# A change to a kernel

A Trainium2 kernel in raw Bass. Each change is traced through the code before it is run; then its result is given, and at the end why.

## The inputs

From the reference program:

~~~python
kernel_name = 'mk_adj_preln_d2_adj_r2_da2dc6'
_drawn_inputs = setup_inputs
def setup_inputs(seed: int=0):
    np.random.seed(seed)
    _w = jnp.asarray
    def _rec_inputs():
        import jax
        import jax.numpy as jnp
        _gk = jax.random.key(seed)
        x = -0.0002037 + 1 * jax.random.normal(jax.random.fold_in(_gk, 1), (5000, 128), jnp.float32)
        _a = jax.random.bernoulli(jax.random.fold_in(_gk, 2), 0.0004, (5000, 5000))
        _a = jnp.logical_or(_a, jnp.swapaxes(_a, -1, -2))
        _a = jnp.logical_or(_a, jnp.eye(5000, dtype=bool))
        _af = _a.astype(jnp.float32)
        adj = _af
        return (x, adj)
    x, adj = _rec_inputs()
    def _L0_gnn_setup():
        import jax, jax.numpy as jnp
        import numpy as np
        N = 5000
        F = 128
        C = 16
        AL = 0.1
        EPS = 1e-12
        key = jax.random.key(seed)
        k1, k2, k3, k4 = jax.random.split(key, 4)
        A = (jax.random.uniform(k1, (N, N)) > 0.99).astype(jnp.float32)
        x = jax.random.normal(k2, (N, F), dtype=jnp.float32)
        h0 = jax.random.normal(k3, (N, F), dtype=jnp.float32)
        labels = jax.random.randint(k4, (N,), 0, C)
        y = jax.nn.one_hot(labels, C, dtype=jnp.float32)
        return {'input': x, 'A': A, 'h0': h0, 'y': y}
    _L0_gnn_all = _L0_gnn_setup()
    _L0_gnn_in = {k: v for k, v in _L0_gnn_all.items() if k in ('h0', 'y')}
    del _L0_gnn_all
    def _L1_gnn_setup():
        import jax, jax.numpy as jnp
        import numpy as np
        N = 5000
        NFEAT = 128
        NHID = 128
        key = jax.random.key(seed)
        k1, k2, k3, k4 = jax.random.split(key, 4)
        x = jax.random.normal(k1, (N, NFEAT), dtype=jnp.float32)
        adj = jax.random.uniform(k2, (N, N), dtype=jnp.float32)
        stdv = 1.0 / np.sqrt(NHID)
        weight = jax.random.uniform(k3, (2 * NFEAT, NHID), dtype=jnp.float32, minval=-stdv, maxval=stdv)
        bias = jax.random.uniform(k4, (NHID,), dtype=jnp.float32, minval=-stdv, maxval=stdv)
        return {'x': x, 'adj': adj, 'weight': weight, 'bias': bias}
    _L1_gnn_all = _L1_gnn_setup()
    _L1_gnn_in = {k: v for k, v in _L1_gnn_all.items() if k in ('weight', 'bias')}
    del _L1_gnn_all
    return {'x': x, 'adj': adj, 'L0_gnn_h0': _L0_gnn_in['h0'], 'L0_gnn_y': _L0_gnn_in['y'], 'L1_gnn_weight': _L1_gnn_in['weight'], 'L1_gnn_bias': _L1_gnn_in['bias']}
def setup_inputs(seed=0):
    import zlib
    import numpy as np
    out = dict(_drawn_inputs(seed))
    spreads = {}
    factors = {'L1_gnn_bias': 3.172}
    for name, (base, spread) in spreads.items():
        noise = np.random.default_rng([zlib.crc32(name.encode()), seed]).standard_normal(out[name].shape)
        drawn = base * np.exp(spread * noise) if base else spread * noise
        out[name] = jnp.asarray(drawn.astype(out[name].dtype))
    for name, factor in factors.items():
        out[name] = (out[name] * factor).astype(out[name].dtype)
    return out
~~~

## The kernel

This version passes the check below. Parts that the changes do not touch are left out, as marked.

~~~python
from contextlib import ExitStack
import concourse.bass as bass
from concourse import mybir
F32 = mybir.dt.float32
F16 = mybir.dt.float16
BF16 = mybir.dt.bfloat16
F8 = mybir.dt.float8e4
U8 = mybir.dt.uint8
U32 = mybir.dt.uint32
I32 = mybir.dt.int32
ALU = mybir.AluOpType
ACT = mybir.ActivationFunctionType
AX = mybir.AxisListType
P = 128
LN_EPS = 1e-5
L1_EPS = 1e-12
ALPHA = 0.1
def binary_path(nc, x, adj, h0, y, weight, bias, out, unfit):
    N, F = x.shape
    C = y.shape[1]
    FULL = N // P
    REST = N - FULL * P
    TILES = FULL + 1
    SIDE = 4
    WIDE = SIDE * P
    STRIPS = TILES // SIDE
    LAST = STRIPS - 1
    CHUNK = 8
    CHUNKS = TILES // CHUNK
    HALF = CHUNK * P // 2
    BANKS = 4
    MASKS = 4
    SLOTS = 8
    LAG = 3
    EXTRA = 3
    BY_SCALAR = (0, 5)
    AT_NORM, AT_TOTAL, AT_MEAN, AT_SQUARE = 5, (14, 16, 17, 18), 19, (21, 23, 25, 26)
    AT_ROOT, AT_INVERT, AT_RELU, AT_HIGH = 28, 30, (32, 34, 35, 37), 38
    SUM = 2 * F + 1
    SCALE = 4096.0
    OTHER = 2.0 ** -12
    ROUND = 1.5 * 2.0 ** 23
    X_PIECES = 4
    PIECE = TILES // X_PIECES
    KEPT = 2
    ROUNDS = (LAST - 1) // KEPT
    def nodes_of(t):
        return P if t < FULL else REST
    def parts(s):
        return [nodes_of(SIDE * s + a) if isinstance(s, int) else P for a in range(SIDE)]
    def wide(s):
        return sum(parts(s))
    ctx = ExitStack()
    with ctx:
        def sb(name, shape, dt=F32):
            return ctx.enter_context(nc.sbuf_tensor(name, shape, dt))
        def bank(name):
            return ctx.enter_context(nc.psum_tensor(name, [P, WIDE], F32))
        def sem(name):
            return ctx.enter_context(nc.semaphore(name))
        raw = sb("raw", [P, CHUNKS, SIDE, CHUNK * P])
        first = sb("first", [P, TILES, SUM], F16)
        second = sb("second", [P, TILES, 2 * F], F16)
        nodes = sb("nodes", [P, TILES, F])
        kept = sb("kept", [P, TILES, WIDE], F8)
        kept_last = sb("kept_last", [P, TILES, wide(LAST)], F8)
        label_row = sb("label_row", [P, TILES * P], BF16)
        mask = sb("mask", [P, MASKS, WIDE], BF16)
        masked = sb("masked", [P, SLOTS, WIDE], F8)
        sums = sb("sums", [P, SIDE, SUM])
        label = sb("label", [P, TILES])
        stats = sb("stats", [P, TILES, 6])
        mean2 = sb("mean2", [P, TILES])
        variance = sb("variance", [P, TILES])
        total = sb("total", [P, SIDE])
        less_mean = sb("less_mean", [P, SIDE])
        apart = sb("apart", [P, TILES])
        spread = sb("spread", [P, TILES])
        gain = sb("gain", [P, TILES])
        offset = sb("offset", [P, TILES])
        scaled = sb("scaled", [P, 2, WIDE])
        norm = sb("norm", [P, SIDE])
        some = sb("some", [P, TILES])
        equal = sb("equal", [P, TILES])
        some_all = sb("some_all", [P, STRIPS, TILES])
        equal_all = sb("equal_all", [P, STRIPS, TILES])
        ident = sb("ident", [P, P])
        one = sb("one", [P, 1])
# ... lines 89 to 93 left out
        real = sb("real", [P, 1])
        def support_bank(q, k):
            return turn_ps[BANKS - 1] if first_of(q) else sum_ps[k]
        kept_dram = nc.dram_tensor("kept_dram", [STRIPS, P, TILES, WIDE], U8, kind="Internal").ap()
        h0_stage = second[:, :, :].bitcast(F32)
        spare = raw[:, :, :, :].rearrange("p c a f -> p (c a f)")[:, KEPT * TILES * WIDE // 4:]
        own, own_t, support_t, partial, result = (spare[:, k * WIDE:(k + 1) * WIDE] for k in range(5))
        inner, outer = (spare[:, k * WIDE:k * WIDE + STRIPS * TILES] for k in (5, 6))
        kept_slots = raw[:, :, :, :].rearrange("p c a f -> p (c a f)").bitcast(F8)
        start = kept_last[:, 0:FULL, :].rearrange("p t i -> p (t i)")
        at = 0
        def at_start(width, dt, size):
            nonlocal at
            at += width * size
            return start[:, at - width * size:at].bitcast(dt)
        def by_class(ap):
            return ap.rearrange("p (t c) -> p t c", c=C)
        labels, hot = (by_class(at_start(TILES * C, F32, 4)) for _ in range(2))
        ones = at_start(P, F32, 4)
# ... lines 113 to 116 left out
        again_labels, again_hot, zeros = (by_class(spare[:, k * WIDE:k * WIDE + TILES * C]) for k in (7, 9, 11))
        def kept_slot(k):
            return kept_slots[:, k * TILES * WIDE:(k + 1) * TILES * WIDE].rearrange("p (t i) -> p t i", i=WIDE)
        turn_ps = [bank(f"turn_ps{i}") for i in range(BANKS)]
        sum_ps = [bank(f"sum_ps{i}") for i in range(SIDE)]
        constants = sem("constants")
        CONSTANTS = 18
# ... lines 124 to 129 left out
        spilled = [sem(f"spilled{c}") for c in range(CHUNKS)]
        kept_in = [sem(f"kept_in{k}") for k in range(KEPT)]
        labelled = sem("labelled")
        warmed = sem("warmed")
# ... lines 134 to 144 left out
        high_ready = sem("high_ready")
        split = sem("split")
        joined = sem("joined")
        turned = sem("turned")
# ... lines 149 to 152 left out
        counted = sem("counted")
        sums_copied = sem("sums_copied")
        norm_ready = sem("norm_ready")
        x1_ready = sem("x1_ready")
# ... lines 157 to 161 left out
        operands = sem("operands")
        supported = sem("supported")
        product = sem("product")
        result_ready = sem("result_ready")
# ... lines 166 to 173 left out
        def by_tile(ap):
            return ap[0:FULL * P, :].rearrange("(t p) f -> p t f", p=P)
        def over_strips(eng, body, stop=LAST):
            body(0)
            with eng.Fori(1, stop) as s:
                body(s)
            for s in range(stop, STRIPS):
                body(s)
        def over_strips2(eng, body, after_first=None):
            body(LAST, 0, 0, KEPT + 1)
            if after_first:
                after_first()
            body(LAST - 1, 1, 0, KEPT)
            with eng.Fori(0, ROUNDS) as r:
                for k in range(KEPT):
                    body(r * KEPT + k, r * KEPT + (k + 2), r, k)
        def first_of(s):
            return isinstance(s, int) and s == 0
        def pieces(s, exact):
            if exact and isinstance(s, int) and s == LAST:
                return [(P, slice(SIDE * s, FULL), 0, SIDE - 1), (REST, slice(FULL, TILES), SIDE - 1, 1)]
            return [(P, bass.ds(s * SIDE, SIDE), 0, SIDE)]
        def combine(vector, link, k):
            a, m, u, st = apart[:, 0:k], mean2[:, 0:k], variance[:, 0:k], stats[:, 0:k, :]
            vector.tensor_tensor(m, st[:, :, 1], st[:, :, 4], ALU.add)
            vector.tensor_tensor(u, st[:, :, 2], st[:, :, 5], ALU.add)
            link(vector.tensor_tensor(a, st[:, :, 1], st[:, :, 4], ALU.subtract))
            link(vector.tensor_tensor(a, a, a, ALU.mult))
            link(vector.tensor_scalar(a, a, 0.25 * F, None, ALU.mult))
            vector.tensor_tensor(u, u, a, ALU.add).then_inc(varied, 1)
        def flat(ap):
            return ap[:, :, :].rearrange("p s t -> p (s t)")
        def chunk_columns(c):
            return c * CHUNK * P, min(N, (c + 1) * CHUNK * P)
        with nc.Block() as block:
            @block.sync
            def _(sp):
# ... lines 211 to 218 left out
                def load(s, c):
                    lo, hi = chunk_columns(c)
                    full = sum(n == P for n in parts(s))
                    sp.dma_start(raw[:, c, 0:full, 0:hi - lo],
                                 adj[bass.ds(s * WIDE, full * P), lo:hi].rearrange("(a p) f -> p a f", p=P)
                                 ).then_inc(raw_in[c], 16)
                    if full < SIDE:
                        sp.dma_start(raw[0:REST, c, full, 0:hi - lo], adj[FULL * P:N, lo:hi]).then_inc(raw_in[c], 16)
                for cols, loaded in ((slice(0, HALF), raw_start), (slice(HALF, CHUNK * P), raw_in[0])):
                    sp.dma_start(raw[:, 0, :, cols], adj[0:WIDE, cols].rearrange("(a p) f -> p a f", p=P)
                                 ).then_inc(loaded, 16)
# ... lines 230 to 235 left out
                def strip(s):
                    for c in range(CHUNKS):
                        sp.wait_ge(turned, s * TILES + (c + 1) * CHUNK)
                        if not isinstance(s, int) or s < LAST:
                            load(s + 1, c)
                        if not isinstance(s, int) or s < LAST - 1:
                            sp.wait_ge(kept_ready, s * TILES + (c + 1) * CHUNK)
                            sp.sem_inc(passed["sp"], 1)
                            sp.dma_start(kept_dram[bass.ds(s, 1), :, c * CHUNK:(c + 1) * CHUNK, :]
                                         .rearrange("s p t i -> p (s t) i"),
                                         kept[:, c * CHUNK:(c + 1) * CHUNK, :].bitcast(U8)).then_inc(spilled[c], 16)
                over_strips(sp, strip, LAST - 1)
                for c in range(CHUNKS):
                    sp.wait_ge(spilled[c], 16 * (LAST - 1))
                def fetch(s, k):
                    sp.dma_start(kept_slot(k).bitcast(U8), kept_dram[bass.ds(s, 1), :, :, :].rearrange("s p t i -> p (s t) i")
                                 ).then_inc(kept_in[k], 16)
                sp.dma_start(w[:, :, :], weight.rearrange("(k p) n -> p k n", p=F)).then_inc(w_loaded, 16)
                sp.dma_start(b_all[:, :], bias.rearrange("(o n) -> o n", o=1).to_broadcast([P, F])
                             ).then_inc(w_loaded, 16)
                for k in range(KEPT):
                    fetch(k, k)
                sp.wait_ge(spare_cleared, 2)
# ... lines 259 to 265 left out
                def store(s):
                    sp.dma_start(out[bass.ds(s * WIDE, WIDE), :].rearrange("(a p) f -> p a f", p=P),
                                 result[:, :].rearrange("p (a f) -> p a f", f=F)).then_inc(stored, 16)
                sp.wait_ge(result_ready, 2)
                store(LAST - 1)
                def again(r, more):
                    for k in range(KEPT):
                        s = r * KEPT + k
                        sp.wait_ge(result_ready, s + 3)
                        store(s)
                        if more:
                            fetch(s + KEPT, k)
                with sp.Fori(0, ROUNDS - 1) as r:
                    again(r, True)
                again(ROUNDS - 1, False)
                sp.wait_ge(stored, 16 * (LAST + 2))
            @block.tensor
            def _(pe):
                pe.wait_ge(constants, CONSTANTS)
                pe.wait_ge(labelled, 1)
                nc.tensor.transpose(turn_ps[0][0:TILES, 0:P], label[:, :], ident[:, :]).then_inc(label_turned, 1)
                pe.wait_ge(label_turn_copied, 1)
                for g in range(STRIPS):
                    if g >= SIDE:
                        pe.wait_ge(label_rows, g - SIDE + 1)
                    for a in range(SIDE):
                        t = g * SIDE + a
                        last = nc.tensor.matmul(sum_ps[g % SIDE][:, a * P:(a + 1) * P],
                                                ident16[:, t:t + 1].to_broadcast([TILES, P]), label_t[:, :],
                                                start=True, stop=True)
                    last.then_inc(spread_out, 1)
                pe.wait_ge(label_rows, STRIPS)
                pe.sem_inc(summed, SLOTS)
                def turn(s, j):
                    c = j // CHUNK
                    if first_of(s) and j < HALF // P:
                        if j == 0:
                            pe.wait_ge(raw_start, 16)
                    elif j % CHUNK == (HALF // P if first_of(s) and c == 0 else 0):
                        pe.wait_ge(raw_in[c], s * 16 + (16 if not isinstance(s, int) or s < LAST else 32))
                    pe.wait_ge(masked_ready, s * TILES + (j + 1))
                    col = (j % CHUNK) * P
                    for a, n in enumerate(parts(s)):
                        last = nc.tensor.transpose(turn_ps[j % BANKS][0:nodes_of(j), a * P:a * P + n],
                                                   raw[0:n, c, a, col:col + nodes_of(j)], ident[0:n, 0:n])
                    last.then_inc(turned, 1)
                def multiply(s, j):
                    pe.wait_ge(masked_ready, s * TILES + (j + 1 + BANKS))
                    if j % SIDE == 0 and isinstance(s, int) and s == 0:
                        pe.wait_ge(split, j // SIDE + 1)
                    pe.sem_inc(passed["pe"], 1)
                    for a, n in enumerate(parts(s)):
                        if j == 0 and not first_of(s):
                            pe.wait_ge(sums_copied, (s - 1) * SIDE + (a + 1))
                            pe.sem_inc(passed["pe"], 1)
                        last = nc.tensor.matmul(sum_ps[a][0:n, 0:SUM], masked[:, j % SLOTS, a * P:a * P + n],
                                                first[:, j, :], start=j == 0, stop=j == TILES - 1)
                    last.then_inc(summed, 1)
                for j in range(LAG):
                    turn(0, j)
                def strip(s):
                    for j in range(TILES):
                        if j == 0:
                            for i in range(LAG, LAG + EXTRA):
                                turn(s, i)
                        if EXTRA <= j < TILES - LAG:
                            turn(s, j + LAG)
                        elif j >= TILES - LAG and (not isinstance(s, int) or s < LAST):
                            turn(s + 1, j + LAG - TILES)
                        multiply(s, j)
                over_strips(pe, strip, LAST - 1)
                def turn_own(q):
                    pe.wait_ge(own_joined, q + 1)
                    pe.sem_inc(passed["pe"], 1)
                    for a in range(SIDE):
                        last = nc.tensor.transpose(turn_ps[0][:, a * P:(a + 1) * P], own[:, a * P:(a + 1) * P], ident[:, :])
                    last.then_inc(own_turned, 1)
                def multiply_own(q):
                    pe.wait_ge(operands, q * 2 + 1)
                    if first_of(q):
                        pe.wait_ge(w_loaded, 32)
                    else:
                        pe.wait_ge(product_read, q)
                    pe.sem_inc(passed["pe"], 1)
                    for a in range(SIDE):
                        last = nc.tensor.matmul(turn_ps[1][:, a * F:(a + 1) * F], own_t[:, a * P:(a + 1) * P],
                                                w[:, 0, :], start=True, stop=True)
                    last.then_inc(product, 1)
                def finish(q):
                    pe.wait_ge(operands, q * 2 + 2)
                    pe.sem_inc(passed["pe"], 1)
                    for a in range(SIDE):
                        last = nc.tensor.matmul(turn_ps[2][:, a * F:(a + 1) * F], support_t[:, a * P:(a + 1) * P],
                                                w[:, 1, :], start=True, stop=True)
                    last.then_inc(product, 1)
                def strip2(s, q, r, k):
                    if not isinstance(q, int):
                        pe.wait_ge(kept_in[k], r * 16 + 16)
                        pe.sem_inc(passed["pe"], 1)
                    src = kept_last if first_of(q) else kept if isinstance(q, int) else kept_slot(k)
                    for j in range(TILES):
                        if first_of(q) and j % SIDE == 0:
                            pe.wait_ge(split, STRIPS + j // SIDE + 1)
                        for part in range(2):
                            last = nc.tensor.matmul(support_bank(q, k)[:, 0:wide(s)], second[:, j, part * F:(part + 1) * F],
                                                    src[:, j, 0:wide(s)],
                                                    start=j == 0 and part == 0, stop=j == TILES - 1 and part == 1)
                        if not first_of(q):
                            if j == SIDE:
                                finish(q - 1)
                            if j == CHUNK:
                                turn_own(q)
                            if j == 2 * CHUNK:
                                multiply_own(q)
                    last.then_inc(supported, 1)
                    if first_of(q):
                        turn_own(q)
                        multiply_own(q)
                over_strips2(pe, strip2)
                finish(STRIPS - 1)
                pe.wait_ge(bad_ready, 1)
                nc.tensor.matmul(turn_ps[3][0:1, 0:1], bad[:, 3:4], one[:, :],
                                 start=True, stop=True).then_inc(bad_summed, 1)
            @block.scalar
            def _(act):
                act.wait_ge(constants, CONSTANTS)
                nc.scalar.activation(tiny[:, :], eps[:, :], ACT.Sqrt, bias=eps[:]).then_inc(warmed, 1)
                act.wait_ge(warmed, 1)
                act.wait_ge(label_turned, 1)
                nc.scalar.activation(label_t[:, :], turn_ps[0][0:TILES, 0:P], ACT.Copy).then_inc(label_turn_copied, 1)
                for g in range(STRIPS):
                    act.wait_ge(spread_out, g + 1)
                    nc.scalar.activation(label_row[:, g * WIDE:(g + 1) * WIDE], sum_ps[g % SIDE][:, :],
                                         ACT.Copy).then_inc(label_rows, 1)
                act.wait_ge(varied, 1)
                nc.scalar.activation(spread[:, :], variance[:, :], ACT.Sqrt, bias=eps[:],
                                     scale=1.0 / (F * SCALE ** 2)).then_inc(rooted, 1)
                def rectify(index, buffer, s, tiles, layer):
                    if layer == 1:
                        act.wait_ge(inverted, 1)
                        if index >= 2:
                            act.wait_ge(split, index - 1)
                    else:
                        act.wait_ge(inverted, s + 2)
                        act.wait_ge(split, index)
                    act.sem_inc(passed["act"], 1)
                    for a in tiles:
                        k = s * SIDE + a if layer == 1 else a
                        last = nc.scalar.activation(scaled[:, buffer, a * F:(a + 1) * F], nodes[:, s * SIDE + a, :],
                                                    ACT.Relu, bias=offset[:, k:k + 1], scale=gain[:, k:k + 1])
                    if SIDE - 1 in tiles:
                        last.then_inc(rectified, 1)
                def rectify_centred(index, buffer, order):
                    act.wait_ge(centred, order + 1)
                    nc.scalar.activation(scaled[:, buffer, :], scaled[:, buffer, :], ACT.Relu).then_inc(rectified, 1)
                def keep_high(index, buffer, target, s):
                    act.wait_ge(rectified, index + 1)
                    act.sem_inc(passed["act"], 1)
                    for rows, tiles, lo, n in pieces(s, target is second):
                        last = nc.scalar.activation(target[0:rows, tiles, 0:F],
                                                    scaled[0:rows, buffer, lo * F:(lo + n) * F]
                                                    .rearrange("p (a f) -> p a f", f=F), ACT.Copy)
                    last.then_inc(high_ready, 1)
                def add_up(s, tiles):
                    act.wait_ge(x1_ready, s + 2)
                    act.wait_ge(split, s + STRIPS)
                    act.sem_inc(passed["act"], 1)
                    for a in tiles:
                        last = nc.scalar.activation(scaled[:, 0, a * F:(a + 1) * F], nodes[:, s * SIDE + a, :], ACT.Copy,
                                                    accum_out=total[:, a:a + 1])
                    if SIDE - 1 in tiles:
                        last.then_inc(totalled, 1)
                def add_squares(s, tiles):
                    act.wait_ge(mean_ready, s + 1)
                    act.sem_inc(passed["act"], 1)
                    for a in tiles:
                        last = nc.scalar.activation(scaled[:, 0, a * F:(a + 1) * F], nodes[:, s * SIDE + a, :], ACT.Square,
                                                    bias=less_mean[:, a:a + 1], accum_out=variance[:, a:a + 1])
                    if SIDE - 1 in tiles:
                        last.then_inc(varied, 1)
                def copy_sums(s, tiles):
                    act.wait_ge(summed, (s + 1) * TILES + SLOTS)
                    act.wait_ge(x1_ready, s + 1)
                    act.sem_inc(passed["act"], 1)
                    for a in tiles:
                        n = parts(s)[a]
                        nc.scalar.activation(sums[0:n, a, :], sum_ps[a][0:n, 0:SUM], ACT.Copy).then_inc(sums_copied, 1)
                def strip(s):
                    for j in range(TILES):
                        if j % CHUNK == 0:
                            act.wait_ge(counted, s * CHUNKS + (j // CHUNK + 1))
                            if not first_of(s) and not (isinstance(s, int) and s == LAST):
                                act.wait_ge(spilled[j // CHUNK], s * 16)
                        act.wait_ge(turned, s * TILES + (j + 1))
                        act.sem_inc(passed["act"], 1)
                        r = nodes_of(j)
                        target = kept_last if isinstance(s, int) and s == LAST else kept
                        nc.scalar.activation(target[0:r, j, 0:wide(s)], turn_ps[j % BANKS][0:r, 0:wide(s)].bitcast(U32),
                                             ACT.Sign, accum_out=some[0:r, j:j + 1],
                                             saturate=False).then_inc(kept_ready, 1)
                        if first_of(s):
                            if j == 0:
                                rectify(0, 0, 0, range(SIDE), 1)
                                keep_high(0, 0, first, 0)
                            k = j // SIDE + 1
                            if k in BY_SCALAR:
                                rectify(k, k % 2, k, [j % SIDE], 1)
                            elif k < STRIPS and j % SIDE == 1:
                                rectify_centred(k, k % 2, [i for i in range(STRIPS) if i not in BY_SCALAR].index(k))
                            if k < STRIPS and j % SIDE == SIDE - 1:
                                keep_high(k, k % 2, first, k)
                        else:
                            if j in (2, 3):
                                copy_sums(s - 1, range((j - 2) * SIDE // 2, (j - 1) * SIDE // 2))
# ... lines 480 to 487 left out
                            if j in AT_RELU:
                                rectify(s + (STRIPS - 1), 0, s - 1, [AT_RELU.index(j)], 2)
                            if j == AT_HIGH:
                                keep_high(s + (STRIPS - 1), 0, second, s - 1)
                over_strips(act, strip)
                copy_sums(LAST, range(SIDE))
                add_up(LAST, range(SIDE))
                add_squares(LAST, range(SIDE))
                act.wait_ge(varied, STRIPS + 1)
                nc.scalar.activation(spread[:, 0:SIDE], variance[:, 0:SIDE], ACT.Sqrt, bias=eps[:],
                                     scale=1.0 / (F * SCALE ** 2)).then_inc(rooted, 1)
                rectify(2 * STRIPS - 1, 0, LAST, range(SIDE), 2)
                keep_high(2 * STRIPS - 1, 0, second, LAST)
                def strip2(s, q, r, k):
                    act.wait_ge(own_turned, q + 1)
                    nc.scalar.activation(own_t[:, :], turn_ps[0][:, :], ACT.Copy, scale=1.0 / SCALE).then_inc(operands, 1)
                    act.wait_ge(supported, q + 1)
                    nc.scalar.activation(support_t[:, 0:wide(s)], support_bank(q, k)[:, 0:wide(s)], ACT.Copy,
                                         scale=1.0 / SCALE).then_inc(operands, 1)
                over_strips2(act, strip2)
            @block.vector
            def _(v):
                done = [0]
                def link(instruction):
                    done[0] += 1
                    instruction.then_inc(vector_steps, 1)
                    v.wait_ge(vector_steps, done[0])
# ... lines 515 to 523 left out
                for k in range(X_PIECES):
                    v.wait_ge(x_loaded[k], 32 if k == X_PIECES - 1 else 16)
                    for t in range(k * PIECE, (k + 1) * PIECE):
                        last = nc.vector.bn_stats(stats[:, t, :], nodes[:, t, :])
                link(last)
                combine(nc.vector, link, TILES)
                def invert(link, k):
                    link(nc.vector.reciprocal(gain[:, 0:k], spread[:, 0:k]))
                    nc.vector.scalar_tensor_tensor(out=offset[:, 0:k], in0=mean2[:, 0:k], scalar=-0.5, in1=gain[:, 0:k],
                                                   op0=ALU.mult, op1=ALU.mult).then_inc(inverted, 1)
# ... lines 534 to 536 left out
                LINKS = 2
                def make_mask(s, j):
                    nc.vector.tensor_scalar(mask[:, j % MASKS, :], label_row[:, bass.ds(s * WIDE, WIDE)],
                                            label[:, j:j + 1], OTHER, ALU.is_equal, ALU.max).then_inc(mask_made, 1)
                def norms(s, link):
                    v.wait_ge(sums_copied, (s + 1) * SIDE)
                    link(nc.vector.tensor_scalar(norm[:, :], sums[:, :, SUM - 1], L1_EPS, SCALE / (1.0 - ALPHA),
                                                 ALU.max, ALU.mult))
                    nc.vector.reciprocal(norm[:, :], norm[:, :]).then_inc(norm_ready, 1)
                def means(s):
                    v.wait_ge(totalled, s + 1)
                    nc.vector.tensor_scalar(less_mean[:, :], total[:, :], -1.0 / F, None, ALU.mult).then_inc(mean_ready, 1)
                def reinvert(s, link):
                    v.wait_ge(rooted, s + 2)
                    link(nc.vector.reciprocal(gain[:, 0:SIDE], spread[:, 0:SIDE]))
                    nc.vector.tensor_tensor(offset[:, 0:SIDE], less_mean[:, :], gain[:, 0:SIDE], ALU.mult
                                            ).then_inc(inverted, 1)
                v.wait_ge(label_rows, STRIPS)
                make_mask(0, 0)
                def strip(s):
                    step = [0]
                    def link(instruction):
                        step[0] += 1
                        instruction.then_inc(vector_steps, 1)
                        v.wait_ge(vector_steps, (s - 1) * LINKS + (before + step[0]))
                    for j in range(TILES):
                        if j % CHUNK == 0:
                            v.wait_ge(counted, s * CHUNKS + (j // CHUNK + 1))
                        v.wait_ge(kept_ready, s * TILES + (j + 1))
                        v.wait_ge(summed, s * TILES + (j + 1))
# ... lines 567 to 590 left out
                def strip2(s, q, r, k):
                    def each(f):
                        for piece in pieces(s, True):
                            last = f(*piece)
                        return last
                    def cols(ap, rows, lo, n):
                        return ap[0:rows, lo * F:(lo + n) * F].rearrange("p (a f) -> p a f", f=F)
                    if not first_of(q):
                        v.wait_ge(result_ready, q)
                    v.wait_ge(product, q * 2 + 1)
                    each(lambda rows, tiles, lo, n: nc.vector.tensor_tensor(
                        cols(partial, rows, lo, n), cols(turn_ps[1], rows, lo, n),
                        b_all[0:rows, :].unsqueeze(1).to_broadcast([rows, n, F]), ALU.add)).then_inc(added, 1)
                    v.wait_ge(added, q * 2 + 1)
                    v.wait_ge(product, q * 2 + 2)
                    each(lambda rows, tiles, lo, n: nc.vector.tensor_tensor(
                        cols(partial, rows, lo, n), cols(partial, rows, lo, n), cols(turn_ps[2], rows, lo, n),
                        ALU.add)).then_inc(added, 1)
                    v.wait_ge(added, q * 2 + 2)
                    v.sem_inc(product_read, 1)
                    if not first_of(q):
                        v.wait_ge(stored, q * 16 + 16)
                    each(lambda rows, tiles, lo, n: nc.vector.scalar_tensor_tensor(
                        out=cols(result, rows, lo, n), in0=cols(partial, rows, lo, n), scalar=0.0,
                        in1=nodes[0:rows, tiles, :], op0=ALU.max, op1=ALU.add)).then_inc(result_ready, 1)
                def check():
                    v.wait_ge(counted, STRIPS * CHUNKS + CHUNKS)
                    link(nc.vector.tensor_scalar(inner[:, :], flat(equal_all), ROUND, ROUND, ALU.add, ALU.subtract))
                    link(nc.vector.tensor_tensor(outer[:, :], flat(equal_all), inner[:, :], ALU.subtract))
# ... lines 620 to 638 left out
            def _(pool):
                constant = [0]
                def known(instruction):
                    constant[0] += 1
                    instruction.then_inc(constants, 1)
                def then(instruction):
                    known(instruction)
                    pool.wait_ge(constants, constant[0])
# ... lines 647 to 669 left out
                def link(instruction):
                    done[0] += 1
                    instruction.then_inc(pool_steps, 1)
                    pool.wait_ge(pool_steps, done[0])
# ... lines 674 to 676 left out
                def buffered(buffer):
                    return scaled[:, buffer, :].rearrange("p (a f) -> p a f", f=F)
                def split_low(index, buffer, target, s):
                    pool.wait_ge(high_ready, index + 1)
                    pool.sem_inc(passed["pool"], 1)
                    for rows, tiles, lo, n in pieces(s, target is second):
                        last = nc.gpsimd.tensor_tensor(target[0:rows, tiles, F:2 * F],
                                                       buffered(buffer)[0:rows, lo:lo + n, :],
                                                       target[0:rows, tiles, 0:F], ALU.subtract)
                    last.then_inc(split, 1)
                def centre(k):
                    if k >= 2:
                        pool.wait_ge(split, k - 1)
                    tiles = slice(k * SIDE, (k + 1) * SIDE)
                    link(nc.gpsimd.tensor_tensor(buffered(k % 2), nodes[:, tiles, :],
                                                 gain[:, tiles].unsqueeze(2).to_broadcast([P, SIDE, F]), ALU.mult))
                    nc.gpsimd.tensor_tensor(buffered(k % 2), buffered(k % 2),
                                            offset[:, tiles].unsqueeze(2).to_broadcast([P, SIDE, F]),
                                            ALU.add).then_inc(centred, 1)
# ... lines 696 to 702 left out
                STARTED = 2
                LINKS = 4
                def add_start(s, link):
                    tiles = bass.ds(s * SIDE, SIDE)
                    link(nc.gpsimd.tensor_tensor(buffered(1), stage[:, tiles, :],
                                                 tenth[:, :].unsqueeze(1).to_broadcast([P, SIDE, F]), ALU.mult))
                    link(nc.gpsimd.tensor_tensor(nodes[:, tiles, :], nodes[:, tiles, :], buffered(1), ALU.add))
                def put_counts(s, c):
                    pool.wait_ge(masked_ready, s * TILES + ((c + 1) * CHUNK + BANKS))
                    pool.sem_inc(passed["pool"], 1)
                    cols = slice(c * CHUNK, (c + 1) * CHUNK)
                    nc.gpsimd.tensor_copy(some_all[:, s, cols], some[:, cols]).then_inc(pool_counts, 1)
                    nc.gpsimd.tensor_copy(equal_all[:, s, cols], equal[:, cols]).then_inc(pool_counts, 1)
                    pool.wait_ge(pool_counts, s * (2 * CHUNKS) + 2 * (c + 1))
                    pool.sem_inc(counted, 1)
                def linker(s):
                    step = [0]
                    def link(instruction):
                        step[0] += 1
                        instruction.then_inc(pool_steps, 1)
                        if first_of(s):
                            pool.wait_ge(pool_steps, before + step[0])
                        else:
                            pool.wait_ge(pool_steps, (s - 1) * LINKS + (before + STARTED + step[0]))
                        pool.sem_inc(passed["pool"], 1)
                    return link
                def residual(s, link):
                    pool.wait_ge(norm_ready, s + 1)
                    pool.sem_inc(passed["pool"], 1)
                    tiles = bass.ds(s * SIDE, SIDE)
                    link(nc.gpsimd.tensor_tensor(buffered(1), sums[:, :, 0:F], sums[:, :, F:2 * F], ALU.add))
                    link(nc.gpsimd.tensor_tensor(buffered(1), buffered(1),
                                                 norm[:, :].unsqueeze(2).to_broadcast([P, SIDE, F]), ALU.mult))
                    nc.gpsimd.tensor_tensor(nodes[:, tiles, :], nodes[:, tiles, :], buffered(1),
                                            ALU.add).then_inc(x1_ready, 1)
                def strip(s):
                    link = linker(s)
                    put_counts(s, 0)
                    if not first_of(s):
                        residual(s - 1, link)
                    put_counts(s, 1)
                    put_counts(s, 2)
                    add_start(s, link)
                    put_counts(s, 3)
                    put_counts(s, 4)
                    if not first_of(s):
                        split_low(s + (STRIPS - 1), 0, second, s - 1)
# ... lines 750 to 753 left out
                def strip2(s, q, r, k):
                    if first_of(q):
                        pool.wait_ge(split, 2 * STRIPS)
                        pool.sem_inc(passed["pool"], 1)
                        nc.gpsimd.memset(support_t[:, wide(LAST):WIDE], 0.0).then_inc(spare_cleared, 1)
                        nc.gpsimd.memset(again_labels[:, FULL, :], 0.0).then_inc(spare_cleared, 1)
                        pool.wait_ge(spare_cleared, 2)
                    else:
                        pool.wait_ge(own_turned, q)
                    pool.sem_inc(passed["pool"], 1)
                    tiles = bass.ds(s * SIDE, SIDE)
                    nc.gpsimd.tensor_tensor(own.rearrange("p (a f) -> p a f", f=F), second[:, tiles, 0:F], second[:, tiles, F:2 * F],
                                            ALU.add).then_inc(own_joined, 1)
                over_strips2(pool, strip2)
def general_path(nc, x, adj, h0, y, weight, bias, out, guard):
    N, F = x.shape
    C = y.shape[1]
    FULL = N // P
    REST = N - FULL * P
    TILES = FULL + 1
    GROUP = 4
    GROUPS = TILES // GROUP
    SLOTS = 2
    def rows(k):
        return P if k < FULL else REST
    ctx = ExitStack()
    with ctx:
        def sb(name, shape):
            return ctx.enter_context(nc.sbuf_tensor("g_" + name, shape, F32))
        def bank(name):
            return ctx.enter_context(nc.psum_tensor("g_" + name, [P, GROUP * P], F32))
        def sem(name):
            return ctx.enter_context(nc.semaphore("g_" + name))
# ... lines 787 to 836 left out
        LOADS = 8
        def over_tiles(eng, body):
            with eng.Fori(0, FULL) as t:
                body(t, P)
            body(FULL, REST)
        def by_tile(ap):
            return ap[0:FULL * P, :].rearrange("(t p) f -> p t f", p=P)
        with nc.Block() as block:
            @block.gpsimd
            def _(pool):
                with guard(pool):
                    nc.gpsimd.memset(ones[:], 1.0).then_inc(constants, 1)
                    nc.gpsimd.memset(eps[:], LN_EPS).then_inc(constants, 1)
                    nc.gpsimd.memset(stats[:], 1.0).then_inc(constants, 1)
                    nc.gpsimd.memset(labels_t[:], 0.0).then_inc(constants, 1)
                    pool.wait_ge(constants, 4)
                    nc.gpsimd.affine_select(out=ident[:], in_=ones[:], compare_op=ALU.is_equal, fill=0.0,
                                            base=0, pattern=[[-1, P]], channel_multiplier=1).then_inc(constants, 1)
            @block.sync
            def _(sp):
                with guard(sp):
                    for whole, part in ((nodes, x), (start, h0), (labels, y)):
                        sp.dma_start(whole[:, 0:FULL, :], by_tile(part)).then_inc(loaded, 16)
                        sp.dma_start(whole[0:REST, FULL, :], part[FULL * P:N, :]).then_inc(loaded, 16)
                    sp.dma_start(w[:, :, :], weight.rearrange("(k p) n -> p k n", p=F)).then_inc(loaded, 16)
                    sp.dma_start(b_row[:, :], bias.rearrange("(o n) -> o n", o=1)).then_inc(loaded, 16)
                    for layer in range(2):
                        def load(t, n):
                            sp.wait_ge(turned, (t + layer * TILES) * GROUPS + 1)
                            sp.dma_start(raw[0:n, :], adj[bass.ds(t * P, n), :]).then_inc(raw_loaded, 16)
# ... lines 867 to 872 left out
            def _(pe):
                with guard(pe):
# ... lines 875 to 887 left out
                    for layer in range(2):
                        pe.wait_ge(hidden_ready, TILES * (layer + 1))
                        def tile(t, n):
                            at = t + layer * TILES
                            pe.wait_ge(raw_loaded, at * 16 + 16)
                            def turn(g):
                                pe.wait_ge(ready, at * GROUPS + (g + 1))
                                for b in range(GROUP):
                                    k = g * GROUP + b
                                    last = nc.tensor.transpose(adj_ps[g % SLOTS][0:rows(k), b * P:b * P + n],
                                                               raw[0:n, k * P:k * P + rows(k)], ident[0:n, 0:n])
                                    if layer == 0:
                                        last = nc.tensor.matmul(mask_ps[g % SLOTS][:, b * P:b * P + n],
                                                                labels_t[:, k * P:(k + 1) * P],
                                                                labels_t[:, bass.ds(t * P, n)],
                                                                start=True, stop=True)
                                last.then_inc(turned, 1)
# ... lines 905 to 924 left out
                            if layer == 1:
                                pe.wait_ge(operands_ready, t * 2 + 1)
                                nc.tensor.transpose(own_ps[:, 0:n], own[0:n, :], ident[0:n, 0:n]).then_inc(tile_summed, 1)
                                pe.wait_ge(operands_ready, t * 2 + 2)
                                nc.tensor.matmul(out_ps[0:n, 0:F], own_t[:, 0:n], w[:, 0, :], start=True, stop=False)
# ... lines 930 to 935 left out
            def _(act):
                with guard(act):
                    act.wait_ge(constants, 5)
                    for layer in range(2):
                        act.wait_ge(moments_ready, layer + 1)
                        nc.scalar.activation(spread[:], variance[:], ACT.Sqrt,
                                             bias=eps[:]).then_inc(spread_ready, 1)
# ... lines 943 to 949 left out
                        def one(t, n):
                            step = [0]
                            def link(instruction):
                                step[0] += 1
                                instruction.then_inc(vector_steps, 1)
                                v.wait_ge(vector_steps, t * per_tile[0] + (before + step[0]))
                            body(t, n, link)
                        def counted(t, n):
                            step = [0]
                            def link(instruction):
                                step[0] += 1
                                instruction.then_inc(vector_steps, 1)
                                v.wait_ge(vector_steps, before + step[0])
                            body(t, n, link)
                            per_tile[0] = step[0]
# ... lines 965 to 970 left out
                        def link(instruction):
                            done[0] += 1
                            instruction.then_inc(vector_steps, 1)
                            v.wait_ge(vector_steps, done[0])
# ... lines 975 to 990 left out
                        def normalize(t, n, link):
                            link(nc.vector.tensor_scalar(scaled[0:n, :], nodes[0:n, t, :], mean[0:n, bass.ds(t, 1)],
                                                         inverse[0:n, bass.ds(t, 1)],
                                                         ALU.subtract, ALU.mult))
                            nc.vector.tensor_scalar(hidden[0:n, t, :], scaled[0:n, :], 0.0, None,
                                                    ALU.max).then_inc(hidden_ready, 1)
                            v.wait_ge(hidden_ready, t + (layer * TILES + 1))
# ... lines 998 to 1017 left out
                                def each(f):
                                    blocks = range(GROUP)
                                    if whole and n == P:
                                        return f(P, slice(0, GROUP * P))
                                    for b in blocks:
                                        last = f(rows(g * GROUP + b), slice(b * P, b * P + n))
                                    return last
# ... lines 1025 to 1059 left out
def program(nc, x, adj, h0, y, weight, bias, out):
    with nc.sbuf_tensor("unfit", [1, 1], I32) as unfit:
        binary_path(nc, x, adj, h0, y, weight, bias, out, unfit)
        def unfit_only(eng):
            return eng.If(eng.value_load(unfit[0:1, 0:1]) != 0)
        general_path(nc, x, adj, h0, y, weight, bias, out, unfit_only)
_INS = ['x', 'adj', 'L0_gnn_h0', 'L0_gnn_y', 'L1_gnn_weight', 'L1_gnn_bias']
def kernel(**inputs):
# ... lines 1068 to 1073 left out
    for name in _INS:
        a = _np.ascontiguousarray(inputs[name])
        arrays[f"in_{name}"] = a
        args.append(nc.dram_tensor(f"in_{name}", a.shape, _mybir.dt.from_np(a.dtype), kind="ExternalInput").ap())
    out = nc.dram_tensor("out", inputs["x"].shape, _mybir.dt.float32, kind="ExternalOutput").ap()
# ... lines 1079 to 1082 left out
~~~

## The check

Each version is built for the chip and then run in the instruction-level simulator with its race detector on. The run must end, and the outputs must be finite and agree with the reference within bounds. A version can fail by a data race, a semaphore race, a deadlock, NaN or inf, wrong values, a read of memory that it has not written, or a refusal by the build. The simulator fills memory that was never written with NaN and refuses most reads of bytes that still belong to an earlier tile.

## Change 1, to the kernel above

~~~diff
--- before.py
+++ after.py
@@ -36,6 +36,7 @@
     BY_SCALAR = (0, 5)
     AT_NORM, AT_TOTAL, AT_MEAN, AT_SQUARE = 5, (14, 16, 17, 18), 19, (21, 23, 25, 26)
     AT_ROOT, AT_INVERT, AT_RELU, AT_HIGH = 28, 30, (32, 34, 35, 37), 38
+    BEGUN = SIDE
     SUM = 2 * F + 1
     SCALE = 4096.0
     OTHER = 2.0 ** -12
@@ -358,29 +359,43 @@
                         last = nc.tensor.matmul(turn_ps[2][:, a * F:(a + 1) * F], support_t[:, a * P:(a + 1) * P],
                                                 w[:, 1, :], start=True, stop=True)
                     last.then_inc(product, 1)
+                def gather(s, q, k, j):
+                    src = kept_last if first_of(q) else kept if isinstance(q, int) else kept_slot(k)
+                    for part in range(2):
+                        last = nc.tensor.matmul(support_bank(q, k)[:, 0:wide(s)], second[:, j, part * F:(part + 1) * F],
+                                                src[:, j, 0:wide(s)],
+                                                start=j == 0 and part == 0, stop=j == TILES - 1 and part == 1)
+                    return last
                 def strip2(s, q, r, k):
+                    if first_of(q):
+                        for j in range(TILES):
+                            if j % SIDE == 0:
+                                if j == TILES - SIDE:
+                                    pe.wait_ge(sums_copied, STRIPS * SIDE)
+                                    for i in range(BEGUN):
+                                        gather(LAST - 1, 1, KEPT, i)
+                                pe.wait_ge(split, STRIPS + j // SIDE + 1)
+                            last = gather(s, q, k, j)
+                        last.then_inc(supported, 1)
+                        return
                     if not isinstance(q, int):
                         pe.wait_ge(kept_in[k], r * 16 + 16)
                         pe.sem_inc(passed["pe"], 1)
-                    src = kept_last if first_of(q) else kept if isinstance(q, int) else kept_slot(k)
                     for j in range(TILES):
-                        if first_of(q) and j % SIDE == 0:
-                            pe.wait_ge(split, STRIPS + j // SIDE + 1)
-                        for part in range(2):
-                            last = nc.tensor.matmul(support_bank(q, k)[:, 0:wide(s)], second[:, j, part * F:(part + 1) * F],
-                                                    src[:, j, 0:wide(s)],
-                                                    start=j == 0 and part == 0, stop=j == TILES - 1 and part == 1)
-                        if not first_of(q):
-                            if j == SIDE:
-                                finish(q - 1)
-                            if j == CHUNK:
-                                turn_own(q)
-                            if j == 2 * CHUNK:
-                                multiply_own(q)
+                        if not isinstance(q, int) or j >= BEGUN:
+                            last = gather(s, q, k, j)
+                        if isinstance(q, int):
+                            if j == 5:
+                                turn_own(0)
+                            if j == 8:
+                                multiply_own(0)
+                        if j == 11:
+                            finish(q - 1)
+                        if j == 15:
+                            turn_own(q)
+                        if j == 22:
+                            multiply_own(q)
                     last.then_inc(supported, 1)
-                    if first_of(q):
-                        turn_own(q)
-                        multiply_own(q)
                 over_strips2(pe, strip2)
                 finish(STRIPS - 1)
                 pe.wait_ge(bad_ready, 1)
~~~

### Trace

1. The hunks in order.
 - Constants: `BEGUN = SIDE` is 4. No buffer changes.
 - `gather(s, q, k, j)`: the two matmuls of one tile are lifted out. They read `second` and `kept_last`, `kept` or `kept_slot(k)`, and write `support_bank(q, k)`.
 - `strip2`, first branch: for q=0, `turn_own(0)` and `multiply_own(0)` leave. At j=36 a wait on `sums_copied` and four early gathers for q=1 into `sum_ps[2]` come in.
 - `strip2`, general branch: q=1 skips j<4 and performs `turn_own(0)` at j=5 and `multiply_own(0)` at j=8. The other pieces move to j=11, 15 and 22. Among the semaphores touched: `own_joined`, `own_turned`, `operands`, `product`, `product_read`, `supported`.

2. Constants by hand: FULL=39, REST=8, TILES=40, STRIPS=10, LAST=9, KEPT=2, ROUNDS=4. `over_strips2` calls (9,0,0,3), then (8,1,0,2), then q = 2..9 with k = 0, 1 alternating. The early call `gather(LAST - 1, 1, KEPT, i)` has the arguments of the second call: s=8, q=1, k=2. It therefore selects `sum_ps[2]`, `kept`, and `wide(8)` = 512, the same operands that j=4..39 will use. Each output is 512 fp32 columns, exactly one bank.

3. Is tile coverage of q=1 complete? i=0..3 are issued early and `j >= BEGUN` gives 4..39, so 40 tiles of two parts. `start` is true only at i=0 part 0, and `stop` at j=39 part 1. For register q, `not isinstance(q, int)` keeps all 40. `last` is bound before `.then_inc(supported, 1)` in each branch, which fires once per q.

4. Two accumulation groups are now open together: q=0 in `turn_ps[3]` (tiles 36..39 remain) and q=1 in `sum_ps[2]`. The Trainium skill's PSUM page says a `first_mm` clears the written bits of its own 2 KiB bank only. Each of these tensors is a full [128, 512] fp32 bank, so the start in `sum_ps[2]` leaves the group in `turn_ps[3]` intact. Between the early gathers and j=4 of q=1, PE writes only `turn_ps[3]`. At j=5, 8 and 11 it writes `turn_ps[0]`, `[1]` and `[2]`. Nothing clears `sum_ps[2]`.

5. Does the early write overtake ScalarE's last read of `sum_ps[2]`? `copy_sums(LAST, range(SIDE))` performs `sums_copied` increments 37..40, after 9*4=36 for strips 0..8. The new line `pe.wait_ge(sums_copied, STRIPS * SIDE)` needs 40, so even the read of `sum_ps[3]` is complete. The increment sits on the reading activation itself. Only ScalarE increments it in the lines printed, in one FIFO, so no mixture of increments can meet 40 early.

6. Are the new gathers' inputs written? `second` tiles 0..3 are completed by split_low index 10, the eleventh `split`. PE already waited `STRIPS + 0 + 1` = 11 at j=0. The writer still outstanding at j=36 is `split_low` for strip 9, which touches tiles 36..39 only. ScalarE's `keep_high(19, ...)` likewise writes tiles 36..39. No overlap with tiles 0..3 exists.

7. `kept` must hold strip 8. ScalarE's target is `kept_last` only when s==9, so the Fori's last trip, s=8, leaves its signs in `kept`. VectorE waits `kept_ready` before each mask step and PE waits `masked_ready` up to strip 9, so strip 8's writes precede every strip2 matmul. Nothing printed overwrites `kept` afterwards.

8. Can the new wait deadlock? Before it, PE waits at j=32 for `split` 19, made of 10 first-layer splits plus 9 from strips 1..9. `copy_sums(LAST)` needs `summed` 408: 8 from `pe.sem_inc(summed, SLOTS)` and 400 from multiplies already issued before strip2. It also needs `x1_ready` 10, on lines partly left out, but `split` 20 already lay behind that chain through `add_up` and `keep_high`. The new wait is met no later than the one following it. None of that chain waits for `supported`, `own_turned` or `product`.

9. First-strip handshake at its new place. At the end of q=0 `supported` is 1. In q=1, j=5, `turn_own(0)` waits `own_joined` 1; GpSimd raises it after `split` 20, the two memsets and the add, with no PE signal required for q=0. ScalarE then gets `own_turned` 1, writes `own_t`, raises `operands` to 1, sees `supported` 1, writes `support_t` and raises `operands` to 2. PE at j=8 waits for 1 and `w_loaded` 32; at j=11 `finish(0)` waits for 2. All have producers ahead of them.

10. Does `finish(0)` read unwritten `support_t` columns? `wide(9)` = 392, so ScalarE writes 0:392. GpSimd's memset fills 392:512 and is waited for by `pool.wait_ge(spare_cleared, 2)` before `own_joined`. PE passed `own_joined` at j=5, before j=11. The bytes are written and ordered. `w` arrives before `multiply_own(0)`, hence before `finish(0)` too.

11. The product order is `multiply_own(0)`=1, `finish(0)`=2, `multiply_own(1)`=3; then in q=2 `finish(1)`=4, `multiply_own(2)`=5. VectorE's waits `q * 2 + 1` and `q * 2 + 2` still match bank `turn_ps[1]` and bank `turn_ps[2]`. The last one, `finish(9)`, follows the loop and makes 20.

12. Reuse of the small banks and buffers.
 - `turn_own(1)` at j=15 rewrites `turn_ps[0]`. PE passed `operands` 1 at j=8, so ScalarE has read it.
 - ScalarE rewrites `own_t` only after `own_turned` 2, from a transpose behind `multiply_own(0)` on PE. The Trainium skill's TensorE page says matmuls complete in program order.
 - ScalarE rewrites `support_t` for q=1 after `supported` 2, behind `finish(0)`. In a middle trip, q=5, `finish(4)` at j=11 precedes `supported` 6.
 - GpSimd rewrites `own` for q=1 after `own_turned` 1.

13. Could `multiply_own(q)` at j=22 wait for ever on `product_read` q? For q=1 VectorE needs `product` 2, supplied at j=11 of the same strip. Its read of both banks then precedes the increment, guarding `turn_ps[1]` now and `turn_ps[2]` for `finish(1)` later. For q=9 it needs `product` 18, from `finish(8)` at j=11. No cycle.

14. Support banks in the loop: q=4 starts `sum_ps[0]` again after q=2. ScalarE's read for q=2 raises `operands` to 6, waited for in `finish(2)` during q=3. q=2 and q=3 start on `sum_ps[0]` and `sum_ps[1]`, both behind the `sums_copied` 40 wait. `turn_ps[3]`, read for q=0 by ScalarE, is next written by the final bad-count matmul, long after `operands` 2.

15. Fetches: `fetch(s + KEPT, k)` follows `result_ready` s+3. For s=0 that needs `finish(2)`, issued in q=3 at j=11 from the other slot. q=4 then waits `kept_in[0]` 32, which can arrive. Delaying `finish` from j=4 to j=11 never moves it past the strip. `passed["pe"]` increments keep their count, as each helper runs once per q.

16. Weighing: no fault was found. The riskiest new access is the early start in `sum_ps[2]` against ScalarE's last copy, closed by `pe.wait_ge(sums_copied, STRIPS * SIDE)`. Next is the delayed first handshake, closed by `operands` 1 and 2 being reachable from `own_joined` 1 and `supported` 1. Remaining doubt lies in left-out lines such as VectorE's check. The forecast is a pass.

Verdict before the run: it passes the check (chance of passing: 91 in 100).

### Result

The version passed the check.

## Why change 1 passed

A near version failed with a data race:

~~~text
PsumBankConflict: PSUM bank conflict (core 0): PE WRITE(sum_ps2) and the earlier Activation READ(sum_ps2) both use PSUM bank 6, partitions 0-31, and nothing orders them: the earlier instruction is Activation instruction #604 and engine PE is only synchronized with Activation instructions through #601.
Prior Instruction I-3439 : ACT Activation out=[dt.float32@sums_set+514:[[1028, 128], [1, 257]]] in=[dt.float32@sum_ps2_set:[[512, 128], [1, 257]], 0, 1, 0] func=ActivationFunctionType.Copy  update:S[sums_copied]++1
[cut]
~~~

From that version to this one:

~~~diff
--- before.py
+++ after.py
@@ -372,4 +372,5 @@
                             if j % SIDE == 0:
                                 if j == TILES - SIDE:
+                                    pe.wait_ge(sums_copied, STRIPS * SIDE)
                                     for i in range(BEGUN):
                                         gather(LAST - 1, 1, KEPT, i)
~~~

The weak point is the early `gather(LAST - 1, 1, KEPT, i)` at j=36 of q=0. It starts a new group in `sum_ps[2]`, the bank that `copy_sums(LAST, range(SIDE))` empties. Without the added line, PE's latest wait before it is for `split` 19, which covers strip 8's split. Neither that wait nor the earlier printed ones cover ScalarE's last copies.

The near version shows this: PE's write to `sum_ps2` meets Activation instruction #604, the `Copy` out of `sum_ps2`, while PE is synchronized only through #601. The one differing line, `pe.wait_ge(sums_copied, STRIPS * SIDE)`, waits for 40. Strips 0..8 give 36 and the last strip gives 37..40; the `sum_ps[2]` copy is 39, and each increment sits on the copy itself.

In the kernel before the change, q=1 began only after `split` 20, which follows `keep_high(2 * STRIPS - 1, 0, second, LAST)`, itself behind those copies in ScalarE's order.

The deciding rule is in the message: a PSUM bank access by two engines must be ordered. The Trainium skill's PSUM page agrees, since a TensorE write beside a ScalarE read in one bank and quadrant is a collision. The new start clears bits in its own bank only, so q=0's open group in `turn_ps[3]` survives.

The trace in hindsight. The forecast was right. Step 5 decided it: it counts the last copies as 37..40 and closes the read of `sum_ps[2]` with the wait for 40, which the near version's message confirms is needed. Step 7 rests partly on left-out lines, since the increments of `masked_ready` are not printed; step 8 says the same of `x1_ready`. The pass settles in the simulator that the added wait does not deadlock and that the moved handshake for q=0 completes. The chip was not run.

To carry over. When an accumulation is started early in a PSUM bank that another engine still empties, count that engine's increments to the last read of that bank and check that a wait covers it before the first matmul. A wait for an earlier strip's later stage does not.
